# A change to a kernel

A Trainium2 kernel in Tile for eight cores. Each change is traced through the code before it is run; then its result is given, and at the end why.

## The inputs

From the reference program:

~~~python
kernel_name = 'mk_seq_preln_d1_jaxref_r2_0fa339'
~~~

The reference program's inputs, by name, type and shape, before any split over the cores:

~~~text
L0_attn_x: bfloat16 [2, 4096, 512]
L0_attn_ln_gamma: bfloat16 [512]
L0_attn_ln_beta: bfloat16 [512]
L0_attn_W_in: bfloat16 [2048, 512]
L0_attn_conv_w: bfloat16 [1024, 1, 4]
L0_attn_conv_b: bfloat16 [1024]
L0_attn_A_log: bfloat16 [1024, 16]
L0_attn_D_param: bfloat16 [1024]
L0_attn_W_xproj: bfloat16 [33, 1024]
L0_attn_W_dt: bfloat16 [1024, 33]
L0_attn_b_dt: bfloat16 [1024]
L0_attn_W_out: bfloat16 [512, 1024]
L0_ffn_cond: bfloat16 [4, 2048, 256]
L0_ffn_mask: bfloat16 [4, 2048]
L0_ffn_W_shared: bfloat16 [512, 512]
L0_ffn_W_expert: bfloat16 [512, 512]
L0_ffn_W_gate: bfloat16 [512, 7]
L0_ffn_bias: bfloat16 [512]
~~~

## The kernel

This version passes the check below.

~~~python
from concourse import mybir
import concourse.bass as bass
DT = mybir.dt
ALU = mybir.AluOpType
ACTF = mybir.ActivationFunctionType
AX = mybir.AxisListType
BF = DT.bfloat16
FP = DT.float32
T = 512
NCH = 8
NS = 16
EPS = 1e-5
CH4 = ("core_b", "hbm")
def input_shard_spec():
    return {
        "L0_attn_conv_w": (CH4, None, None),
        "L0_attn_conv_b": (CH4,),
        "L0_attn_A_log": (CH4, None),
        "L0_attn_D_param": (CH4,),
        "L0_attn_W_dt": (CH4, None),
        "L0_attn_b_dt": (CH4,),
        "L0_attn_W_xproj": (None, CH4),
        "L0_attn_W_out": (None, CH4),
    }
def kernel(tc, ins, outs):
    nc = tc.nc
    V, S, G, PE = nc.vector, nc.scalar, nc.gpsimd, nc.tensor
    x_in = ins["L0_attn_x"]
    out = outs[0]
    pid = nc.partition_id()
    b = pid // 4
    q = pid % 4
    xgd = [nc.dram_tensor(f"xgd{c}", [8, 128, 512], BF) for c in range(NCH)]
    cd = [nc.dram_tensor(f"cd{c}", [NS, T], BF) for c in range(NCH)]
    og = [nc.dram_tensor(f"og{c}", [8, 128, 512], BF) for c in range(NCH)]
    import contextlib
    with contextlib.ExitStack() as es:
        cp = es.enter_context(tc.tile_pool(name="const", bufs=1))
        pers = es.enter_context(tc.tile_pool(name="pers", bufs=1))
        wk = es.enter_context(tc.tile_pool(name="wk", bufs=2))
        sm = es.enter_context(tc.tile_pool(name="sm", bufs=4))
        ap_ = es.enter_context(tc.tile_pool(name="ap", bufs=4))
        gp = es.enter_context(tc.tile_pool(name="gp", bufs=3))
        psw = es.enter_context(tc.psum_pool(name="psw", bufs=3))
        psy = es.enter_context(tc.psum_pool(name="psy", bufs=2))
        psm = es.enter_context(tc.psum_pool(name="psm", bufs=3))
        rvd = [nc.dram_tensor(f"rvd{c}", [128, 8, 256], BF) for c in range(NCH - 1)]
        rlast = pers.tile([128, 8, 256], BF, name="rlast")
        recv = rvd + [rlast]
        g0 = [pers.tile([128, T], BF, name="g0B"), pers.tile([128, T], BF, name="g0C"), pers.tile([8, T], BF, name="g0D")]
        xpd = [nc.dram_tensor(f"xpd{c}", [8, 33, T], BF) for c in range(NCH)]
        idf = cp.tile([128, 128], FP, name="idf")
        ident = cp.tile([128, 128], BF, name="ident")
        G.memset(idf[:], 1.0)
        G.affine_select(out=idf[:], in_=idf[:], pattern=[[-1, 128]], compare_op=ALU.is_equal,
                        fill=0.0, base=0, channel_multiplier=1)
        V.tensor_copy(out=ident[:], in_=idf[:])
        dmat = cp.tile([128, 129], BF, name="dmat")
        V.memset(dmat[:], 0.0)
        V.tensor_copy(out=dmat[:, 1:129], in_=idf[:])
        V.tensor_sub(out=dmat[:, 0:128], in0=dmat[:, 0:128], in1=ident[:])
        drep = cp.tile([128, 129, NS], BF, name="drep")
        V.tensor_copy(out=drep[:], in_=dmat[:].unsqueeze(2).to_broadcast([128, 129, NS]))
        mhalf = cp.tile([128, 4], FP, name="mhalf")
        V.memset(mhalf[:], -0.5)
        ones1 = cp.tile([1, 128], BF, name="ones1")
        V.memset(ones1[:], 1.0)
        def load(shape, src, name, eng=None, dt=BF):
            t = cp.tile(shape, dt, name=name)
            (eng or nc.sync).dma_start(out=t[:], in_=src)
            return t
        def x_own_tile(t, tok):
            nc.sync.dma_start(out=t, in_=x_in[bass.ds(b, 1), tok, :].rearrange("o p f -> (o p) f"))
        def ln_tiles(xts):
            n = len(xts)
            mv = sm.tile([128, 4, 2], FP, name="mv")
            for i, xt in enumerate(xts):
                st = sm.tile([128, 6], FP, name="bst")
                V.bn_stats(out=st[:], in_=xt[:])
                V.bn_aggr(out=mv[:, i, :], in_=st[:])
            vv = sm.tile([128, 4], FP, name="vv")
            V.tensor_scalar(out=vv[:, 0:n], in0=mv[:, 0:n, 1], scalar1=1.0 + EPS, scalar2=EPS * EPS,
                            op0=ALU.mult, op1=ALU.add)
            rs = sm.tile([128, 4], FP, name="rs")
            G.tensor_tensor(out=rs[:, 0:n], in0=vv[:, 0:n], in1=mhalf[:, 0:n], op=ALU.pow)
            res = []
            for i, xt in enumerate(xts):
                xn = wk.tile([128, 512], BF, name="xn")
                V.tensor_scalar(out=xn[:], in0=xt[:], scalar1=mv[:, i, 0:1], scalar2=rs[:, i:i + 1],
                                op0=ALU.subtract, op1=ALU.mult)
                tp = psm.tile([128, 4, 128], BF, name="tp", tag="mm")
                for k in range(4):
                    PE.transpose(out=tp[:, k, :], in_=xn[:, k * 128:(k + 1) * 128], identity=ident[:])
                res.append(tp)
            return res
        x0 = [wk.tile([128, 512], BF, name="x0", tag="xt", bufs=4) for j in range(4)]
        for j in range(4):
            x_own_tile(x0[j][:], slice(j * 128, (j + 1) * 128))
        win = wk.tile([128, 4, 512], BF, name="win", tag="wnat", bufs=1)
        W_in = ins["L0_attn_W_in"]
        nc.scalar.dma_start(out=win[:, 0:2, :], in_=W_in[bass.ds(q * 256, 256), :].rearrange("(m p) k -> p m k", p=128))
        nc.scalar.dma_start(out=win[:, 2:4, :], in_=W_in[bass.ds(q * 256 + 1024, 256), :].rearrange("(m p) k -> p m k", p=128))
        gam = load([128, 4], ins["L0_attn_ln_gamma"][:].rearrange("(k p) -> p k", p=128), "gam")
        bet = load([128, 4], ins["L0_attn_ln_beta"][:].rearrange("(k p) -> p k", p=128), "bet")
        cw = load([128, 2, 4], ins["L0_attn_conv_w"][:].rearrange("(m p) o k -> p m (o k)", p=128), "cw")
        cb = load([128, 2], ins["L0_attn_conv_b"][:].rearrange("(m p) -> p m", p=128), "cb")
        al = load([128, 2, NS], ins["L0_attn_A_log"][:].rearrange("(m p) n -> p m n", p=128), "al")
        dp = load([128, 2], ins["L0_attn_D_param"][:].rearrange("(m p) -> p m", p=128), "dp")
        wdt = load([128, 2, 33], ins["L0_attn_W_dt"][:].rearrange("(m p) k -> p m k", p=128), "wdt")
        bdt = load([128, 2], ins["L0_attn_b_dt"][:].rearrange("(m p) -> p m", p=128), "bdt")
        wxp = load([33, 256], ins["L0_attn_W_xproj"][:], "wxp")
        wout = load([128, 4, 256], ins["L0_attn_W_out"][:].rearrange("(j p) d -> p j d", p=128), "wout")
        wg = load([128, 4, 7], ins["L0_ffn_W_gate"][:].rearrange("(k p) e -> p k e", p=128), "wg")
        fb = load([1, 512], ins["L0_ffn_bias"][:].rearrange("(o f) -> o f", o=1), "fb")
        def f32(src, shape, name):
            t = cp.tile(shape, FP, name=name)
            V.tensor_copy(out=t[:], in_=src)
            return t
        gamf = f32(gam[:], [128, 4], "gamf")
        cbf = f32(cb[:], [128, 2], "cbf")
        cwf = f32(cw[:], [128, 2, 4], "cwf")
        dpf = f32(dp[:], [128, 2], "dpf")
        bdtf = f32(bdt[:], [128, 2], "bdtf")
        A = cp.tile([128, 2, NS], FP, name="A")
        S.activation(A[:], al[:], ACTF.Exp)
        V.tensor_scalar(out=A[:], in0=A[:], scalar1=-1.0, scalar2=None, op0=ALU.mult)
        Ab = cp.tile([128, 2, NS], FP, name="Ab")
        V.tensor_scalar(out=Ab[:], in0=A[:], scalar1=0.001, scalar2=None, op0=ALU.mult)
        iA = cp.tile([128, 2, NS], FP, name="iA")
        V.tensor_scalar(out=iA[:], in0=A[:], scalar1=1e-8, scalar2=None, op0=ALU.add)
        V.reciprocal(out=iA[:], in_=iA[:])
        iAb = cp.tile([128, 2, NS], BF, name="iAb")
        V.tensor_copy(out=iAb[:], in_=iA[:])
        iAr = cp.tile([128, 2, NS], FP, name="iAr")
        V.tensor_copy(out=iAr[:], in_=iAb[:])
        wt = cp.tile([128, 4, 4, 128], BF, name="wt")
        biasx = cp.tile([128, 4], FP, name="biasx")
        bps = psm.tile([128, 4], FP, name="bps", tag="mm")
        for k in range(4):
            tp = psm.tile([128, 4, 128], BF, name="tp", tag="mm")
            for m in range(4):
                PE.transpose(out=tp[:, m, :], in_=win[:, m, k * 128:(k + 1) * 128], identity=ident[:])
            wraw = wk.tile([128, 4, 128], BF, name="wraw", bufs=1)
            S.copy(wraw[:], tp[:])
            V.tensor_scalar(out=wt[:, k, :, :], in0=wraw[:], scalar1=gamf[:, k:k + 1], scalar2=None, op0=ALU.mult)
            for m in range(4):
                PE.matmul(bps[:, m:m + 1], lhsT=wraw[:, m, :], rhs=bet[:, k:k + 1], start=(k == 0 and m == 0),
                          stop=(k == 3 and m == 3), skip_group_check=True)
        V.tensor_copy(out=biasx[:], in_=bps[:])
        cdg = cp.tile([128, 2, 4, 128], BF, name="cdg")
        idg = cp.tile([128, 2, NS, 128], BF, name="idg")
        for m in range(2):
            for k in range(4):
                V.tensor_scalar(out=cdg[:, m, k, :], in0=ident[:], scalar1=cwf[:, m, k:k + 1], scalar2=None, op0=ALU.mult)
        wxT = cp.tile([128, 2, 33], BF, name="wxT")
        tp = psm.tile([128, 2, 34], BF, name="tpx", tag="mm")
        for m in range(2):
            PE.transpose(out=tp[:, m, 0:33], in_=wxp[:, m * 128:(m + 1) * 128], identity=ident[0:33, 0:33])
        V.tensor_copy(out=wxT[:], in_=tp[:, :, 0:33])
        selF = cp.tile([128, NS], FP, name="selF")
        V.tensor_reduce(out=selF[:], in_=idf[:].rearrange("p (r n) -> p n r", n=NS), axis=AX.X, op=ALU.add)
        bp2 = cp.tile([128, 2], FP, name="bp2")
        V.tensor_reduce(out=bp2[:], in_=idf[:].rearrange("p (h r) -> p h r", h=2), axis=AX.X, op=ALU.add)
        b82 = cp.tile([8, 2], FP, name="b82")
        V.tensor_reduce(out=b82[:], in_=idf[0:8, 0:8].rearrange("p (h r) -> p h r", h=2), axis=AX.X, op=ALU.add)
        pm = cp.tile([128, 1], FP, name="pm")
        V.tensor_copy(out=pm[:], in_=bp2[:, bass.ds(b, 1)])
        pm8 = cp.tile([8, 1], FP, name="pm8")
        V.tensor_copy(out=pm8[:], in_=b82[:, bass.ds(b, 1)])
        sel = cp.tile([128, NS], BF, name="sel")
        V.tensor_scalar(out=sel[:], in0=selF[:], scalar1=pm[:, 0:1], scalar2=None, op0=ALU.mult)
        wdB = cp.tile([128, 2, 128], BF, name="wdB")
        wdC = cp.tile([128, 2, 128], BF, name="wdC")
        wd0 = cp.tile([8, 2, 128], BF, name="wd0")
        for m in range(2):
            for o, dst in ((1, wdB), (17, wdC)):
                rep = wk.tile([128, 8, NS], BF, name="rep", bufs=1)
                V.tensor_copy(out=rep[:], in_=wdt[:, m, o:o + NS].unsqueeze(1).to_broadcast([128, 8, NS]))
                tp = psm.tile([128, 128], BF, name="tpw", tag="mm")
                PE.transpose(out=tp[:], in_=rep[:].rearrange("p r n -> p (r n)"), identity=ident[:])
                V.tensor_scalar(out=dst[:, m, :], in0=tp[:], scalar1=pm[:, 0:1], scalar2=None, op0=ALU.mult)
            rep0 = wk.tile([128, 8], BF, name="rep0")
            V.tensor_copy(out=rep0[:], in_=wdt[:, m, 0:1].to_broadcast([128, 8]))
            tp = psm.tile([8, 128], BF, name="tpw0", tag="mm")
            PE.transpose(out=tp[:], in_=rep0[:], identity=ident[:])
            V.tensor_scalar(out=wd0[:, m, :], in0=tp[:], scalar1=pm8[:, 0:1], scalar2=None, op0=ALU.mult)
        iAT = cp.tile([NS, 2, 128], BF, name="iAT")
        for m in range(2):
            tp = psm.tile([NS, 128], BF, name="tpi", tag="mm")
            PE.transpose(out=tp[:], in_=iAb[:, m, :], identity=ident[:])
            V.tensor_copy(out=iAT[:, m, :], in_=tp[:])
        woT = cp.tile([128, 2, 512], BF, name="woT")
        wsT = cp.tile([128, 4, 512], BF, name="wsT")
        weT = cp.tile([128, 4, 512], BF, name="weT")
        carry = [cp.tile([128, NS], BF, name=f"carry{m}") for m in range(2)]
        def late_weights():
            for m in range(2):
                for n in range(NS):
                    G.tensor_scalar(out=idg[:, m, n, :], in0=ident[:], scalar1=iAr[:, m, n:n + 1], scalar2=0.0,
                                    op0=ALU.mult, op1=ALU.add)
        def ffn_weights():
            for m in range(2):
                tp = psm.tile([128, 4, 128], BF, name="tp", tag="mm")
                for j in range(4):
                    PE.transpose(out=tp[:, j, :], in_=wout[:, j, m * 128:(m + 1) * 128], identity=ident[:])
                S.copy(woT[:, m, :], tp[:].rearrange("p a b -> p (a b)"))
                yield
            for nm, dst in (("L0_ffn_W_shared", wsT), ("L0_ffn_W_expert", weT)):
                src = wk.tile([128, 4, 512], BF, name="wffn", tag="wnat", bufs=1)
                nc.sync.dma_start(out=src[:], in_=ins[nm][:].rearrange("(j p) k -> p j k", p=128))
                for k in range(4):
                    tp = psm.tile([128, 4, 128], BF, name="tp", tag="mm")
                    for j in range(4):
                        PE.transpose(out=tp[:, j, :], in_=src[:, j, k * 128:(k + 1) * 128], identity=ident[:])
                    S.copy(dst[:, k, :], tp[:].rearrange("p a b -> p (a b)"))
                    yield
        cc = es.enter_context(tc.collective(
            replica_groups=[list(range(8))],
            shared_outs=[t[:] for t in recv + g0 + xgd[1:] + xpd[1:] + og], sems=4 * NCH))
        sems = cc.sems
        st = [dict() for _ in range(NCH)]
        def fe0(c):
            d = st[c]
            xt = wk.tile([128, 512], BF, name="xt", tag="xt", bufs=4)
            nc.sync.dma_start(out=xt[:], in_=x_in[bass.ds(b, 1), bass.ds(q * 128 + c * T, 128), :].rearrange("o p f -> (o p) f"))
            yield
            (tp,) = ln_tiles([xt])
            snd = wk.tile([128, 512], BF, name="xsnd", bufs=1)
            S.copy(snd[:], tp[:].rearrange("p a b -> p (a b)"))
            yield
            n = cc.remote_dma_broadcast_einops(xgd[c][:], snd[:], remote_sem=sems[4 * c], repeat="R p f -> S R p f")
            cc.wait_inc(sems[4 * c], n, acquire=[xgd[c][:]])
            xnT = wk.tile([128, 4, 4, 128], BF, name="xnT", bufs=2)
            nc.sync.dma_start(out=xnT[:].rearrange("p j k t -> p j (k t)"),
                              in_=xgd[c][bass.ds(b * 4, 4)].rearrange("j p f -> p j f"))
            d["xnT"] = xnT
            yield
        def fe1(c):
            d = st[c]
            xnT = d["xnT"]
            xpre = wk.tile([128, 2, T + 3], BF, name="xpre", bufs=2)
            d["xpre"] = xpre
            if c == 0:
                V.memset(xpre[:, :, 0:3], 0.0)
            else:
                G.tensor_copy(out=xpre[:, :, 0:3], in_=st[c - 1]["xpre"][:, :, T:T + 3])
            for m in range(2):
                ps = psm.tile([128, T], FP, name="ps_in", tag="mm")
                for k in range(4):
                    PE.matmul(ps[:], lhsT=wt[:, k, m, :], rhs=xnT[:, :, k, :], start=(k == 0), stop=(k == 3))
                S.activation(xpre[:, m, 3:T + 3], ps[:], ACTF.Identity, bias=biasx[:, m:m + 1])
                yield
            xs = wk.tile([128, 2, T], BF, name="xs", bufs=3)
            zs = wk.tile([128, 2, T], BF, name="zs", bufs=3)
            d["xs"], d["zs"] = xs, zs
            for m in range(2):
                ps = psm.tile([128, T], FP, name="ps_cv", tag="mm")
                for k in range(4):
                    PE.matmul(ps[:], lhsT=cdg[:, m, k, :], rhs=xpre[:, m, k:k + T], start=(k == 0), stop=(k == 3))
                S.activation(xs[:, m, :], ps[:], ACTF.Silu, bias=cbf[:, m:m + 1])
            for m in range(2):
                ps = psm.tile([128, T], FP, name="ps_z", tag="mm")
                for k in range(4):
                    PE.matmul(ps[:], lhsT=wt[:, k, 2 + m, :], rhs=xnT[:, :, k, :], start=(k == 0), stop=(k == 3))
                S.activation(zs[:, m, :], ps[:], ACTF.Silu, bias=biasx[:, 2 + m:3 + m])
            yield
            ps = psm.tile([33, T], FP, name="ps_xp", tag="mm")
            for m in range(2):
                PE.matmul(ps[:], lhsT=wxT[:, m, :], rhs=xs[:, m, :], start=(m == 0), stop=(m == 1))
            xpb = wk.tile([33, T], BF, name="xpb", bufs=1)
            S.copy(xpb[:], ps[:])
            sem = sems[4 * c + 1]
            if c == 0:
                d["g"] = g0
                n = 0
                for t, lo, hi in ((g0[0], 1, 17), (g0[1], 17, 33), (g0[2], 0, 1)):
                    n += cc.remote_dma_broadcast_einops(t[:], xpb[lo:hi, :], remote_sem=sem, repeat="R p f -> S (R p) f")
                cc.wait_inc(sem, n, acquire=[t[:] for t in g0])
            else:
                n = cc.remote_dma_broadcast_einops(xpd[c][:], xpb[:], remote_sem=sem, repeat="R p f -> S R p f")
                cc.wait_inc(sem, n, acquire=[xpd[c][:]])
                gb = wk.tile([128, T], BF, name="gb")
                gc = wk.tile([128, T], BF, name="gc")
                gd = wk.tile([8, T], BF, name="gd")
                d["g"] = [gb, gc, gd]
                for r in range(8):
                    nc.sync.dma_start(out=gb[r * 16:r * 16 + 16, :], in_=xpd[c][r, 1:17, :])
                    nc.sync.dma_start(out=gc[r * 16:r * 16 + 16, :], in_=xpd[c][r, 17:33, :])
                nc.sync.dma_start(out=gd[:], in_=xpd[c][:, 0, :])
            yield
            tp = psm.tile([128, 4, 2, 128], BF, name="tp_xT", tag="mm")
            for i in range(4):
                for m in range(2):
                    PE.transpose(out=tp[:, i, m, :], in_=xs[:, m, i * 128:(i + 1) * 128], identity=ident[:])
            xT = wk.tile([128, 4, 2, 128], BF, name="xT", bufs=3)
            S.copy(xT[:], tp[:])
            d["xT"] = xT
            yield
        def fe2(c):
            d = st[c]
            gB, gC, gD = d["g"]
            psc = psm.tile([NS, T], FP, name="ps_c", tag="mm")
            PE.matmul(psc[:], lhsT=sel[:], rhs=gC[:], start=True, stop=True)
            crow = wk.tile([NS, T], BF, name="crow", bufs=1)
            S.copy(crow[:], psc[:])
            nc.sync.dma_start(out=cd[c][:], in_=crow[:])
            d["crow"] = crow
            yield
            dtt = wk.tile([128, 2, T], FP, name="dtt")
            d["dt"] = dtt
            for m in range(2):
                ps = psm.tile([128, T], FP, name="ps_dt", tag="mm")
                PE.matmul(ps[:], lhsT=wdB[:, m, :], rhs=gB[:], start=True, stop=False)
                PE.matmul(ps[:], lhsT=wdC[:, m, :], rhs=gC[:], start=False, stop=False)
                PE.matmul(ps[:], lhsT=wd0[:, m, :], rhs=gD[:], start=False, stop=True)
                S.activation(dtt[:, m, :], ps[:], ACTF.Softplus, bias=bdtf[:, m:m + 1])
            yield
            psb = psm.tile([128, 4, NS], FP, name="ps_bt", tag="mm")
            for i in range(4):
                PE.matmul(psb[:, i, :], lhsT=gB[:, i * 128:(i + 1) * 128], rhs=sel[:], start=True, stop=True,
                          skip_group_check=True)
            bT = wk.tile([128, 4, NS], BF, name="bT")
            V.tensor_copy(out=bT[:], in_=psb[:])
            bd = wk.tile([128, 4, 129, NS], BF, name="bd")
            d["bd"] = bd
            for i in range(4):
                V.tensor_tensor(out=bd[:, i], in0=drep[:], in1=bT[:, i, :].unsqueeze(1).to_broadcast([128, 129, NS]), op=ALU.mult)
                yield
            psb2 = psm.tile([NS, T], FP, name="ps_b", tag="mm")
            PE.matmul(psb2[:], lhsT=sel[:], rhs=gB[:], start=True, stop=True)
            cbp = wk.tile([NS, T], BF, name="cbp", bufs=1)
            V.tensor_tensor(out=cbp[:], in0=psb2[:], in1=crow[:], op=ALU.mult)
            xg = wk.tile([128, 2, T], BF, name="xg")
            d["xg"] = xg
            yield
            for m in range(2):
                ps = psm.tile([128, T], FP, name="ps_g", tag="mm")
                PE.matmul(ps[:], lhsT=iAT[:, m, :], rhs=cbp[:], start=True, stop=True)
                V.scalar_tensor_tensor(out=xg[:, m, :], in0=ps[:], scalar=dpf[:, m:m + 1], in1=d["xs"][:, m, :],
                                       op0=ALU.add, op1=ALU.mult)
                yield
        def load_cbc(c, ng):
            t = wk.tile([128, 4, T], BF, name="cbc", bufs=4)
            nc.sync.dma_start(out=t[:].rearrange("p n t -> p (n t)"),
                              in_=cd[c][ng * 4:ng * 4 + 4, :].rearrange("n t -> (n t)").partition_broadcast(128))
            st[c].setdefault("cbc", {})[ng] = t
        def scan(c, step):
            d = st[c]
            yz = wk.tile([128, 2, T], BF, name="yz")
            d["yz"] = yz
            for m in range(2):
                yp = psy.tile([128, T], FP, name="yp")
                for ng in range(4):
                    if m == 0 and c == 0:
                        load_cbc(c, ng)
                    if m == 1 and c + 1 < NCH:
                        pass
                    gt = gp.tile([128, 4, T], BF, name="gt")
                    for k in range(4):
                        n = ng * 4 + k
                        wp = psw.tile([128, T], FP, name="wp")
                        for i in range(4):
                            w = 129 if i < 3 else 128
                            PE.matmul(wp[:, i * 128:i * 128 + w], lhsT=d["xT"][:, i, m, :], rhs=d["bd"][:, i, 0:w, n],
                                      start=(i == 0), stop=(i == 3 and c == 0), skip_group_check=True)
                        if c > 0:
                            p = st[c - 1]
                            PE.matmul(wp[:, 0:1], lhsT=p["xT"][:, 3, m, :], rhs=p["bd"][:, 3, 128:129, n],
                                      start=False, stop=True, skip_group_check=True)
                        a = ap_.tile([128, T], FP, name="a")
                        S.activation(a[:], d["dt"][:, m, :], ACTF.Exp, scale=A[:, m, n:n + 1], bias=Ab[:, m, n:n + 1])
                        V.tensor_tensor_scan(out=gt[:, k, :], data0=wp[:], data1=a[:],
                                             initial=(0.0 if c == 0 else carry[m][:, n:n + 1]), op0=ALU.add, op1=ALU.mult)
                        step()
                    if c < NCH - 1:
                        G.tensor_copy(out=carry[m][:, ng * 4:ng * 4 + 4], in_=gt[:, :, T - 1])
                    cg = gp.tile([128, 4, T], BF, name="cg", bufs=2)
                    G.tensor_tensor(out=cg[:], in0=gt[:], in1=d["cbc"][ng][:], op=ALU.mult)
                    for k in range(4):
                        n = ng * 4 + k
                        PE.matmul(yp[:], lhsT=idg[:, m, n, :], rhs=cg[:, k, :], start=(n == 0), stop=False)
                PE.matmul(yp[:], lhsT=ident[:], rhs=d["xg"][:, m, :], start=False, stop=True)
                V.tensor_tensor(out=yz[:, m, :], in0=yp[:], in1=d["zs"][:, m, :], op=ALU.mult)
            if c + 1 < NCH:
                for ng in range(4):
                    load_cbc(c + 1, ng)
        def be1(c):
            d = st[c]
            snd = wk.tile([128, 8, 4, 64], BF, name="snd", bufs=1)
            for j in range(4):
                ps = psm.tile([128, T], FP, name="ps_o", tag="mm")
                for m in range(2):
                    PE.matmul(ps[:], lhsT=woT[:, m, j * 128:(j + 1) * 128], rhs=d["yz"][:, m, :], start=(m == 0), stop=(m == 1))
                S.copy(snd[:, :, j, :], ps[:].rearrange("p (s t) -> p s t", s=8))
                yield
            n = cc.remote_dma_broadcast_einops(recv[c][:], snd[:].rearrange("p s j t -> p s (j t)"), remote_sem=sems[4 * c + 2],
                                               rearrange="R p S f -> S p R f")
            cc.wait_inc(sems[4 * c + 2], n, acquire=[recv[c][:]])
            yield
        def be2(c):
            xr = wk.tile([128, 512], BF, name="xr", bufs=1)
            for h in range(2):
                nc.sync.dma_start(out=xr[h * 64:(h + 1) * 64, :], in_=x_in[h, bass.ds(pid * 64 + c * T, 64), :])
            yield
            ps = psm.tile([128, 512], FP, name="ps_x2", tag="mm")
            PE.matmul(ps[:], lhsT=ident[:], rhs=xr[:], start=True, stop=False, skip_group_check=True)
            if c < NCH - 1:
                rt = wk.tile([128, 8, 256], BF, name="rt", bufs=1)
                nc.sync.dma_start(out=rt[:], in_=recv[c][:])
            else:
                rt = rlast
            rv = rt[:].rearrange("p r (j t) -> p r j t", j=4)
            for h in range(2):
                for r in range(4):
                    for j in range(4):
                        PE.matmul(ps[h * 64:(h + 1) * 64, j * 128:(j + 1) * 128], lhsT=rv[:, h * 4 + r, j, :], rhs=ident[:],
                                  start=False, stop=(h == 1 and r == 3 and j == 3), skip_group_check=True)
            x2 = wk.tile([128, 512], BF, name="x2")
            s1 = sm.tile([128, 1], FP, name="s1")
            S.activation(x2[:], ps[:], ACTF.Identity, accum_out=s1[:])
            nmu = sm.tile([128, 1], FP, name="nmu")
            G.tensor_scalar(out=nmu[:], in0=s1[:], scalar1=-1.0 / 512, scalar2=0.0, op0=ALU.mult, op1=ALU.add)
            jk = wk.tile([128, 512], BF, name="jk", bufs=1)
            s2 = sm.tile([128, 1], FP, name="s2")
            S.activation(jk[:], ps[:], ACTF.Square, bias=nmu[:], accum_out=s2[:])
            vv = sm.tile([128, 1], FP, name="vv2")
            G.tensor_scalar(out=vv[:], in0=s2[:], scalar1=1.0 / 512, scalar2=EPS, op0=ALU.mult, op1=ALU.add)
            rs = sm.tile([128, 1], FP, name="rs2")
            G.tensor_tensor(out=rs[:], in0=vv[:], in1=mhalf[:, 0:1], op=ALU.pow)
            nb = sm.tile([128, 1], FP, name="nb")
            G.tensor_tensor(out=nb[:], in0=rs[:], in1=nmu[:], op=ALU.mult)
            yield
            xf = wk.tile([128, 512], BF, name="xf", bufs=1)
            S.activation(xf[:], ps[:], ACTF.Identity, bias=nb[:], scale=rs[:])
            tp = psm.tile([128, 4, 128], BF, name="tp", tag="mm")
            for k in range(4):
                PE.transpose(out=tp[:, k, :], in_=xf[:, k * 128:(k + 1) * 128], identity=ident[:])
            xfT = wk.tile([128, 4, 128], BF, name="xfT", bufs=1)
            S.copy(xfT[:], tp[:])
            yield
            pg = psm.tile([128, 7], FP, name="ps_gate", tag="mm")
            for k in range(4):
                PE.matmul(pg[:], lhsT=xfT[:, k, :], rhs=wg[:, k, :], start=(k == 0), stop=(k == 3))
            lg = sm.tile([128, 8], FP, name="lg")
            V.memset(lg[:, 7:8], -3.0e38)
            V.tensor_copy(out=lg[:, 0:7], in_=pg[:])
            m8 = sm.tile([128, 8], FP, name="m8")
            V.max(out=m8[:], in_=lg[:])
            nm = sm.tile([128, 1], FP, name="nm")
            V.tensor_scalar(out=nm[:], in0=m8[:, 0:1], scalar1=-1.0, scalar2=None, op0=ALU.mult)
            e2 = sm.tile([128, 2], FP, name="e2")
            S.activation(e2[:], m8[:, 0:2], ACTF.Exp, bias=nm[:])
            den = sm.tile([128, 1], FP, name="den")
            V.tensor_add(out=den[:], in0=e2[:, 0:1], in1=e2[:, 1:2])
            V.reciprocal(out=den[:], in_=den[:])
            ew = sm.tile([128, 2], FP, name="ew")
            V.tensor_scalar(out=ew[:], in0=e2[:], scalar1=den[:, 0:1], scalar2=None, op0=ALU.mult)
            wsum = sm.tile([128, 1], FP, name="wsum")
            V.tensor_add(out=wsum[:], in0=ew[:, 0:1], in1=ew[:, 1:2])
            yield
            p1 = psm.tile([128, 512], FP, name="ps_sh", tag="mm")
            for k in range(4):
                PE.matmul(p1[:], lhsT=xfT[:, k, :], rhs=wsT[:, k, :], start=(k == 0), stop=False)
            PE.matmul(p1[:], lhsT=ones1[:], rhs=fb[:], start=False, stop=False)
            PE.matmul(p1[:], lhsT=ident[:], rhs=x2[:], start=False, stop=True)
            sh = wk.tile([128, 512], FP, name="sh", bufs=1)
            S.copy(sh[:], p1[:])
            p2 = psm.tile([128, 512], FP, name="ps_ex", tag="mm")
            for k in range(4):
                PE.matmul(p2[:], lhsT=xfT[:, k, :], rhs=weT[:, k, :], start=(k == 0), stop=(k == 3))
            ot = wk.tile([128, 512], BF, name="ot")
            V.scalar_tensor_tensor(out=ot[:], in0=p2[:], scalar=wsum[:, 0:1], in1=sh[:], op0=ALU.mult, op1=ALU.add)
            yield
            n = cc.remote_dma_broadcast_einops(og[c][:], ot[:], remote_sem=sems[4 * c + 3], repeat="R p f -> S R p f")
            cc.wait_inc(sems[4 * c + 3], n, acquire=[og[c][:]])
            for h in range(2):
                nc.sync.dma_start(out=out[h, c * T:(c + 1) * T, :].rearrange("(r p) f -> r p f", r=8),
                                  in_=og[c][:, h * 64:(h + 1) * 64, :])
            yield
        def run(g):
            for _ in g:
                pass
        tps = ln_tiles(x0)
        xnT0 = wk.tile([128, 4, 4, 128], BF, name="xnT", bufs=2)
        for j in range(4):
            S.copy(xnT0[:, j], tps[j][:])
        st[0]["xnT"] = xnT0
        run(fe1(0))
        late_weights()
        run(fe0(1))
        run(fe2(0))
        run(fe1(1))
        run(fe0(2))
        for c in range(NCH):
            bg = []
            if c == 0:
                bg.append(ffn_weights())
            if c > 0:
                bg.append(be1(c - 1))
            if c + 1 < NCH:
                bg.append(fe2(c + 1))
            if c + 2 < NCH:
                bg.append(fe1(c + 2))
            if c > 0:
                bg.append(be2(c - 1))
            if c + 3 < NCH:
                bg.append(fe0(c + 3))
            def step():
                while bg:
                    try:
                        next(bg[0])
                        return
                    except StopIteration:
                        bg.pop(0)
            scan(c, step)
            while bg:
                step()
        run(be1(NCH - 1))
        run(be2(NCH - 1))
~~~

## The check

Each version is built for the chip and then run in the instruction-level simulator with its race detector on. The run must end, and the outputs must be finite and agree with the reference within bounds. A version can fail by a data race, a semaphore race, a deadlock, NaN or inf, wrong values, a read of memory that it has not written, or a refusal by the build. The simulator fills memory that was never written with NaN and refuses most reads of bytes that still belong to an earlier tile. Tile gives a tile its slot at its first write; tiles of one tag take their slots in the order in which the code first writes them, while other ready work may be reordered; a deadlock over slots is found when the kernel is built.

## Change 1, to the kernel above

~~~diff
--- before.py
+++ after.py
@@ -39,14 +39,13 @@
         pers = es.enter_context(tc.tile_pool(name="pers", bufs=1))
         wk = es.enter_context(tc.tile_pool(name="wk", bufs=2))
         sm = es.enter_context(tc.tile_pool(name="sm", bufs=4))
-        ap_ = es.enter_context(tc.tile_pool(name="ap", bufs=4))
+        ap_ = es.enter_context(tc.tile_pool(name="ap", bufs=7))
         gp = es.enter_context(tc.tile_pool(name="gp", bufs=3))
         psw = es.enter_context(tc.psum_pool(name="psw", bufs=3))
         psy = es.enter_context(tc.psum_pool(name="psy", bufs=2))
         psm = es.enter_context(tc.psum_pool(name="psm", bufs=3))
-        rvd = [nc.dram_tensor(f"rvd{c}", [128, 8, 256], BF) for c in range(NCH - 1)]
-        rlast = pers.tile([128, 8, 256], BF, name="rlast")
-        recv = rvd + [rlast]
+        rvd = [nc.dram_tensor(f"rvd{c}", [128, 8, 256], BF) for c in range(NCH)]
+        recv = rvd
         g0 = [pers.tile([128, T], BF, name="g0B"), pers.tile([128, T], BF, name="g0C"), pers.tile([8, T], BF, name="g0D")]
         xpd = [nc.dram_tensor(f"xpd{c}", [8, 33, T], BF) for c in range(NCH)]
         idf = cp.tile([128, 128], FP, name="idf")
@@ -196,8 +195,7 @@
         def late_weights():
             for m in range(2):
                 for n in range(NS):
-                    G.tensor_scalar(out=idg[:, m, n, :], in0=ident[:], scalar1=iAr[:, m, n:n + 1], scalar2=0.0,
-                                    op0=ALU.mult, op1=ALU.add)
+                    V.tensor_scalar(out=idg[:, m, n, :], in0=ident[:], scalar1=iAr[:, m, n:n + 1], scalar2=None, op0=ALU.mult)
         def ffn_weights():
             for m in range(2):
                 tp = psm.tile([128, 4, 128], BF, name="tp", tag="mm")
@@ -225,9 +223,9 @@
             nc.sync.dma_start(out=xt[:], in_=x_in[bass.ds(b, 1), bass.ds(q * 128 + c * T, 128), :].rearrange("o p f -> (o p) f"))
             yield
             (tp,) = ln_tiles([xt])
+            yield
             snd = wk.tile([128, 512], BF, name="xsnd", bufs=1)
             S.copy(snd[:], tp[:].rearrange("p a b -> p (a b)"))
-            yield
             n = cc.remote_dma_broadcast_einops(xgd[c][:], snd[:], remote_sem=sems[4 * c], repeat="R p f -> S R p f")
             cc.wait_inc(sems[4 * c], n, acquire=[xgd[c][:]])
             xnT = wk.tile([128, 4, 4, 128], BF, name="xnT", bufs=2)
@@ -235,7 +233,7 @@
                               in_=xgd[c][bass.ds(b * 4, 4)].rearrange("j p f -> p j f"))
             d["xnT"] = xnT
             yield
-        def fe1(c):
+        def in_proj_x(c):
             d = st[c]
             xnT = d["xnT"]
             xpre = wk.tile([128, 2, T + 3], BF, name="xpre", bufs=2)
@@ -243,30 +241,76 @@
             if c == 0:
                 V.memset(xpre[:, :, 0:3], 0.0)
             else:
-                G.tensor_copy(out=xpre[:, :, 0:3], in_=st[c - 1]["xpre"][:, :, T:T + 3])
+                S.copy(xpre[:, :, 0:3], st[c - 1]["xpre"][:, :, T:T + 3])
             for m in range(2):
                 ps = psm.tile([128, T], FP, name="ps_in", tag="mm")
                 for k in range(4):
                     PE.matmul(ps[:], lhsT=wt[:, k, m, :], rhs=xnT[:, :, k, :], start=(k == 0), stop=(k == 3))
+                yield
                 S.activation(xpre[:, m, 3:T + 3], ps[:], ACTF.Identity, bias=biasx[:, m:m + 1])
-                yield
-            xs = wk.tile([128, 2, T], BF, name="xs", bufs=3)
-            zs = wk.tile([128, 2, T], BF, name="zs", bufs=3)
-            d["xs"], d["zs"] = xs, zs
-            for m in range(2):
-                ps = psm.tile([128, T], FP, name="ps_cv", tag="mm")
-                for k in range(4):
-                    PE.matmul(ps[:], lhsT=cdg[:, m, k, :], rhs=xpre[:, m, k:k + T], start=(k == 0), stop=(k == 3))
-                S.activation(xs[:, m, :], ps[:], ACTF.Silu, bias=cbf[:, m:m + 1])
-            for m in range(2):
-                ps = psm.tile([128, T], FP, name="ps_z", tag="mm")
-                for k in range(4):
-                    PE.matmul(ps[:], lhsT=wt[:, k, 2 + m, :], rhs=xnT[:, :, k, :], start=(k == 0), stop=(k == 3))
-                S.activation(zs[:, m, :], ps[:], ACTF.Silu, bias=biasx[:, 2 + m:3 + m])
-            yield
+            yield
+        def act_group(c1, c2):
+            jobs = []
+            if c1 is not None:
+                d1 = st[c1]
+                dtt = wk.tile([128, 2, T], FP, name="dtt")
+                d1["dt"] = dtt
+                gB, gC, gD = d1["g"]
+                def mk_dt(m):
+                    def pe():
+                        ps = psm.tile([128, T], FP, name="ps_dt", tag="mm")
+                        PE.matmul(ps[:], lhsT=wdB[:, m, :], rhs=gB[:], start=True, stop=False)
+                        PE.matmul(ps[:], lhsT=wdC[:, m, :], rhs=gC[:], start=False, stop=False)
+                        PE.matmul(ps[:], lhsT=wd0[:, m, :], rhs=gD[:], start=False, stop=True)
+                        return ps
+                    def act(ps):
+                        S.activation(dtt[:, m, :], ps[:], ACTF.Softplus, bias=bdtf[:, m:m + 1])
+                        V.tensor_scalar(out=dtt[:, m, :], in0=dtt[:, m, :], scalar1=0.001, scalar2=None, op0=ALU.add)
+                    return pe, act
+                jobs += [mk_dt(0), mk_dt(1)]
+            if c2 is not None:
+                d2 = st[c2]
+                xs = wk.tile([128, 2, T], BF, name="xs", bufs=3)
+                zs = wk.tile([128, 2, T], BF, name="zs", bufs=4)
+                d2["xs"], d2["zs"] = xs, zs
+                def mk_cv(m):
+                    def pe():
+                        ps = psm.tile([128, T], FP, name="ps_cv", tag="mm")
+                        for k in range(4):
+                            PE.matmul(ps[:], lhsT=cdg[:, m, k, :], rhs=d2["xpre"][:, m, k:k + T], start=(k == 0), stop=(k == 3))
+                        return ps
+                    def act(ps):
+                        S.activation(xs[:, m, :], ps[:], ACTF.Silu, bias=cbf[:, m:m + 1])
+                    return pe, act
+                def mk_z(m):
+                    def pe():
+                        ps = psm.tile([128, T], FP, name="ps_z", tag="mm")
+                        for k in range(4):
+                            PE.matmul(ps[:], lhsT=wt[:, k, 2 + m, :], rhs=d2["xnT"][:, :, k, :], start=(k == 0), stop=(k == 3))
+                        return ps
+                    def act(ps):
+                        S.activation(zs[:, m, :], ps[:], ACTF.Silu, bias=biasx[:, 2 + m:3 + m])
+                    return pe, act
+                jobs += [mk_cv(0), mk_cv(1), mk_z(0), mk_z(1)]
+            fl = []
+            na = 0
+            for i, (pe, act) in enumerate(jobs):
+                fl.append(pe())
+                if len(fl) - na == 3:
+                    jobs[na][1](fl[na])
+                    na += 1
+                yield "hold" if na else None
+            while na < len(jobs):
+                jobs[na][1](fl[na])
+                na += 1
+            yield
+        def xproj(c):
+            d = st[c]
+            xs = d["xs"]
             ps = psm.tile([33, T], FP, name="ps_xp", tag="mm")
             for m in range(2):
                 PE.matmul(ps[:], lhsT=wxT[:, m, :], rhs=xs[:, m, :], start=(m == 0), stop=(m == 1))
+            yield
             xpb = wk.tile([33, T], BF, name="xpb", bufs=1)
             S.copy(xpb[:], ps[:])
             sem = sems[4 * c + 1]
@@ -292,6 +336,7 @@
             for i in range(4):
                 for m in range(2):
                     PE.transpose(out=tp[:, i, m, :], in_=xs[:, m, i * 128:(i + 1) * 128], identity=ident[:])
+            yield
             xT = wk.tile([128, 4, 2, 128], BF, name="xT", bufs=3)
             S.copy(xT[:], tp[:])
             d["xT"] = xT
@@ -301,33 +346,24 @@
             gB, gC, gD = d["g"]
             psc = psm.tile([NS, T], FP, name="ps_c", tag="mm")
             PE.matmul(psc[:], lhsT=sel[:], rhs=gC[:], start=True, stop=True)
-            crow = wk.tile([NS, T], BF, name="crow", bufs=1)
-            S.copy(crow[:], psc[:])
-            nc.sync.dma_start(out=cd[c][:], in_=crow[:])
-            d["crow"] = crow
-            yield
-            dtt = wk.tile([128, 2, T], FP, name="dtt")
-            d["dt"] = dtt
-            for m in range(2):
-                ps = psm.tile([128, T], FP, name="ps_dt", tag="mm")
-                PE.matmul(ps[:], lhsT=wdB[:, m, :], rhs=gB[:], start=True, stop=False)
-                PE.matmul(ps[:], lhsT=wdC[:, m, :], rhs=gC[:], start=False, stop=False)
-                PE.matmul(ps[:], lhsT=wd0[:, m, :], rhs=gD[:], start=False, stop=True)
-                S.activation(dtt[:, m, :], ps[:], ACTF.Softplus, bias=bdtf[:, m:m + 1])
-            yield
             psb = psm.tile([128, 4, NS], FP, name="ps_bt", tag="mm")
             for i in range(4):
                 PE.matmul(psb[:, i, :], lhsT=gB[:, i * 128:(i + 1) * 128], rhs=sel[:], start=True, stop=True,
                           skip_group_check=True)
+            yield
+            crow = wk.tile([NS, T], BF, name="crow", bufs=1)
+            S.copy(crow[:], psc[:])
+            nc.sync.dma_start(out=cd[c][:], in_=crow[:])
             bT = wk.tile([128, 4, NS], BF, name="bT")
             V.tensor_copy(out=bT[:], in_=psb[:])
+            psb2 = psm.tile([NS, T], FP, name="ps_b", tag="mm")
+            PE.matmul(psb2[:], lhsT=sel[:], rhs=gB[:], start=True, stop=True)
+            yield
             bd = wk.tile([128, 4, 129, NS], BF, name="bd")
             d["bd"] = bd
             for i in range(4):
                 V.tensor_tensor(out=bd[:, i], in0=drep[:], in1=bT[:, i, :].unsqueeze(1).to_broadcast([128, 129, NS]), op=ALU.mult)
                 yield
-            psb2 = psm.tile([NS, T], FP, name="ps_b", tag="mm")
-            PE.matmul(psb2[:], lhsT=sel[:], rhs=gB[:], start=True, stop=True)
             cbp = wk.tile([NS, T], BF, name="cbp", bufs=1)
             V.tensor_tensor(out=cbp[:], in0=psb2[:], in1=crow[:], op=ALU.mult)
             xg = wk.tile([128, 2, T], BF, name="xg")
@@ -336,54 +372,67 @@
             for m in range(2):
                 ps = psm.tile([128, T], FP, name="ps_g", tag="mm")
                 PE.matmul(ps[:], lhsT=iAT[:, m, :], rhs=cbp[:], start=True, stop=True)
+                yield
                 V.scalar_tensor_tensor(out=xg[:, m, :], in0=ps[:], scalar=dpf[:, m:m + 1], in1=d["xs"][:, m, :],
                                        op0=ALU.add, op1=ALU.mult)
-                yield
         def load_cbc(c, ng):
-            t = wk.tile([128, 4, T], BF, name="cbc", bufs=4)
+            t = wk.tile([128, 4, T], BF, name="cbc", bufs=3)
             nc.sync.dma_start(out=t[:].rearrange("p n t -> p (n t)"),
                               in_=cd[c][ng * 4:ng * 4 + 4, :].rearrange("n t -> (n t)").partition_broadcast(128))
             st[c].setdefault("cbc", {})[ng] = t
-        def scan(c, step):
-            d = st[c]
-            yz = wk.tile([128, 2, T], BF, name="yz")
-            d["yz"] = yz
-            for m in range(2):
-                yp = psy.tile([128, T], FP, name="yp")
-                for ng in range(4):
-                    if m == 0 and c == 0:
-                        load_cbc(c, ng)
-                    if m == 1 and c + 1 < NCH:
-                        pass
-                    gt = gp.tile([128, 4, T], BF, name="gt")
-                    for k in range(4):
-                        n = ng * 4 + k
-                        wp = psw.tile([128, T], FP, name="wp")
-                        for i in range(4):
-                            w = 129 if i < 3 else 128
-                            PE.matmul(wp[:, i * 128:i * 128 + w], lhsT=d["xT"][:, i, m, :], rhs=d["bd"][:, i, 0:w, n],
-                                      start=(i == 0), stop=(i == 3 and c == 0), skip_group_check=True)
-                        if c > 0:
-                            p = st[c - 1]
-                            PE.matmul(wp[:, 0:1], lhsT=p["xT"][:, 3, m, :], rhs=p["bd"][:, 3, 128:129, n],
-                                      start=False, stop=True, skip_group_check=True)
-                        a = ap_.tile([128, T], FP, name="a")
-                        S.activation(a[:], d["dt"][:, m, :], ACTF.Exp, scale=A[:, m, n:n + 1], bias=Ab[:, m, n:n + 1])
-                        V.tensor_tensor_scan(out=gt[:, k, :], data0=wp[:], data1=a[:],
-                                             initial=(0.0 if c == 0 else carry[m][:, n:n + 1]), op0=ALU.add, op1=ALU.mult)
-                        step()
-                    if c < NCH - 1:
-                        G.tensor_copy(out=carry[m][:, ng * 4:ng * 4 + 4], in_=gt[:, :, T - 1])
-                    cg = gp.tile([128, 4, T], BF, name="cg", bufs=2)
-                    G.tensor_tensor(out=cg[:], in0=gt[:], in1=d["cbc"][ng][:], op=ALU.mult)
-                    for k in range(4):
-                        n = ng * 4 + k
-                        PE.matmul(yp[:], lhsT=idg[:, m, n, :], rhs=cg[:, k, :], start=(n == 0), stop=False)
+        SL = [(c, ng, m, k) for c in range(NCH) for ng in range(4) for m in range(2) for k in range(4)]
+        NSL = len(SL)
+        LA, LW, LAG = 6, 2, 8
+        at, wps, gts, cgs = {}, {}, {}, {}
+        def emit_a(s):
+            c, ng, m, k = SL[s]
+            n = ng * 4 + k
+            a = ap_.tile([128, T], FP, name="a")
+            S.activation(a[:], st[c]["dt"][:, m, :], ACTF.Exp, scale=A[:, m, n:n + 1])
+            at[s] = a
+        def emit_w(s):
+            c, ng, m, k = SL[s]
+            n = ng * 4 + k
+            d = st[c]
+            wp = psw.tile([128, T], FP, name="wp")
+            for i in range(4):
+                w = 129 if i < 3 else 128
+                PE.matmul(wp[:, i * 128:i * 128 + w], lhsT=d["xT"][:, i, m, :], rhs=d["bd"][:, i, 0:w, n],
+                          start=(i == 0), stop=(i == 3 and c == 0), skip_group_check=True)
+            if c > 0:
+                p = st[c - 1]
+                PE.matmul(wp[:, 0:1], lhsT=p["xT"][:, 3, m, :], rhs=p["bd"][:, 3, 128:129, n],
+                          start=False, stop=True, skip_group_check=True)
+            wps[s] = wp
+        def emit_scan(s):
+            c, ng, m, k = SL[s]
+            n = ng * 4 + k
+            g = s // 4
+            if k == 0:
+                gts[g] = gp.tile([128, 4, T], BF, name="gt")
+            gt = gts[g]
+            V.tensor_tensor_scan(out=gt[:, k, :], data0=wps.pop(s)[:], data1=at.pop(s)[:],
+                                 initial=(0.0 if c == 0 else carry[m][:, n:n + 1]), op0=ALU.add, op1=ALU.mult)
+            if k == 3:
+                if c < NCH - 1:
+                    G.tensor_copy(out=carry[m][:, ng * 4:ng * 4 + 4], in_=gt[:, :, T - 1])
+                cg = gp.tile([128, 4, T], BF, name="cg", bufs=2)
+                G.tensor_tensor(out=cg[:], in0=gt[:], in1=st[c]["cbc"][ng][:], op=ALU.mult)
+                cgs[g] = cg
+                del gts[g]
+        def emit_y(s):
+            c, ng, m, k = SL[s]
+            n = ng * 4 + k
+            d = st[c]
+            if n == 0:
+                d[("yp", m)] = psy.tile([128, T], FP, name=f"yp{m}", bufs=1)
+                if m == 0:
+                    d["yz"] = wk.tile([128, 2, T], BF, name="yz")
+            yp = d[("yp", m)]
+            PE.matmul(yp[:], lhsT=idg[:, m, n, :], rhs=cgs[s // 4][:, k, :], start=(n == 0), stop=False)
+            if n == NS - 1:
                 PE.matmul(yp[:], lhsT=ident[:], rhs=d["xg"][:, m, :], start=False, stop=True)
-                V.tensor_tensor(out=yz[:, m, :], in0=yp[:], in1=d["zs"][:, m, :], op=ALU.mult)
-            if c + 1 < NCH:
-                for ng in range(4):
-                    load_cbc(c + 1, ng)
+                V.tensor_tensor(out=d["yz"][:, m, :], in0=yp[:], in1=d["zs"][:, m, :], op=ALU.mult)
         def be1(c):
             d = st[c]
             snd = wk.tile([128, 8, 4, 64], BF, name="snd", bufs=1)
@@ -404,11 +453,8 @@
             yield
             ps = psm.tile([128, 512], FP, name="ps_x2", tag="mm")
             PE.matmul(ps[:], lhsT=ident[:], rhs=xr[:], start=True, stop=False, skip_group_check=True)
-            if c < NCH - 1:
-                rt = wk.tile([128, 8, 256], BF, name="rt", bufs=1)
-                nc.sync.dma_start(out=rt[:], in_=recv[c][:])
-            else:
-                rt = rlast
+            rt = wk.tile([128, 8, 256], BF, name="rt", bufs=1)
+            nc.sync.dma_start(out=rt[:], in_=recv[c][:])
             rv = rt[:].rearrange("p r (j t) -> p r j t", j=4)
             for h in range(2):
                 for r in range(4):
@@ -480,40 +526,70 @@
         def run(g):
             for _ in g:
                 pass
+        es.enter_context(tc.manual_schedule(engines={mybir.EngineType.PE, mybir.EngineType.Activation,
+                                                     mybir.EngineType.DVE, mybir.EngineType.Pool}))
         tps = ln_tiles(x0)
         xnT0 = wk.tile([128, 4, 4, 128], BF, name="xnT", bufs=2)
         for j in range(4):
             S.copy(xnT0[:, j], tps[j][:])
         st[0]["xnT"] = xnT0
-        run(fe1(0))
+        run(in_proj_x(0))
+        run(act_group(None, 0))
+        run(xproj(0))
         late_weights()
         run(fe0(1))
         run(fe2(0))
-        run(fe1(1))
+        for ng in range(3):
+            load_cbc(0, ng)
+        run(in_proj_x(1))
+        run(act_group(0, 1))
+        run(xproj(1))
         run(fe0(2))
+        def chain(*gs):
+            for g in gs:
+                if g is not None:
+                    yield from g
+        next_a = next_w = 0
         for c in range(NCH):
-            bg = []
-            if c == 0:
-                bg.append(ffn_weights())
-            if c > 0:
-                bg.append(be1(c - 1))
-            if c + 1 < NCH:
-                bg.append(fe2(c + 1))
-            if c + 2 < NCH:
-                bg.append(fe1(c + 2))
-            if c > 0:
-                bg.append(be2(c - 1))
-            if c + 3 < NCH:
-                bg.append(fe0(c + 3))
-            def step():
-                while bg:
-                    try:
-                        next(bg[0])
-                        return
-                    except StopIteration:
-                        bg.pop(0)
-            scan(c, step)
-            while bg:
-                step()
+            p1 = c + 1 < NCH
+            p2 = c + 2 < NCH
+            bg = chain(ffn_weights() if c == 0 else None,
+                       fe2(c + 1) if p1 else None,
+                       in_proj_x(c + 2) if p2 else None,
+                       be1(c - 1) if c > 0 else None,
+                       act_group(c + 1 if p1 else None, c + 2 if p2 else None) if p1 else None,
+                       xproj(c + 2) if p2 else None,
+                       be2(c - 1) if c > 0 else None,
+                       fe0(c + 3) if c + 3 < NCH else None)
+            hold = False
+            done = False
+            for j in range(32):
+                s = c * 32 + j
+                while next_w < NSL and next_w <= s + LW and (next_w // 32 == c or j >= 32 - LW):
+                    emit_w(next_w)
+                    next_w += 1
+                if not hold or next_a <= s:
+                    while next_a < NSL and next_a <= s + LA:
+                        emit_a(next_a)
+                        next_a += 1
+                for _ in range(2 if j % 2 else 1):
+                    if not done:
+                        try:
+                            hold = next(bg) == "hold"
+                        except StopIteration:
+                            done = True
+                            hold = False
+                emit_scan(s)
+                if j % 8 == 7:
+                    nxt = c * 4 + j // 8 + 3
+                    if nxt < NCH * 4:
+                        load_cbc(nxt // 4, nxt % 4)
+                if s >= LAG:
+                    emit_y(s - LAG)
+            if not done:
+                print("bg left over", c)
+                run(bg)
+        for s in range(NSL - LAG, NSL):
+            emit_y(s)
         run(be1(NCH - 1))
         run(be2(NCH - 1))
~~~

### Trace

1. Hunks in order.
   - `ap_` goes from 4 to 7 buffers. `rlast` is dropped, and `recv` becomes eight DRAM tensors.
   - `late_weights` moves from Pool to DVE.
   - `fe0` moves a yield.
   - `fe1` splits into `in_proj_x`, `act_group` and `xproj`. The halo copy moves to ACT, `zs` gets 4 buffers, and 0.001 is added to `dtt`.
   - `fe2` loses its dt part and reorders its PSUM tiles (tag "mm", 3 slots).
   - `cbc` goes to 3 buffers.
   - `scan` becomes `emit_a`, `emit_w`, `emit_scan` and `emit_y`. `yp0` and `yp1` get one buffer each.
   - `be2` always loads `rt` from DRAM.
   - The driver enters `tc.manual_schedule` for PE, Activation, DVE and Pool, and interleaves a `chain` with the slots.
   - `bd` (pool default, 2) and `xT` (3) keep their counts.

2. Space. Per partition, `ap_` adds 3·2048 = 6144 bytes and `zs` adds 2048. `rlast` gives back 4096 and `cbc` gives back 4096. The net is 0. PSUM holds 3 (`psw`) + 2 (`yp0`, `yp1`) + 3 (`psm`) = 8 banks, the number the Trainium skill gives on its PSUM page. Space is closed.

3. Arithmetic. The old exponent was A·dt + 0.001·A. The new one is A·(dt + 0.001), through `scalar1=0.001 ... op0=ALU.add`. These are equal. The new slot order (ng, m, k) keeps each `yp{m}` accumulating n = 0..15 in its own bank. `carry[m]` for n is rewritten after the four scans of that group have read it. Closed.

4. Engine legality. `late_weights` on DVE reads SBUF with a [128,1] FP scalar. The halo copy on ACT is SBUF to SBUF. Pool's operands in `emit_scan` are `gt`, `cbc`, `cg` and `carry`, all in SBUF. Closed.

5. Are the background items emitted before their consumers? Calls per pair of slots are 1 + 2, so 48 per chunk. Yields:
   - `ffn_weights` 10, `fe2` 9, `in_proj_x` 3, `be1` 5
   - `act_group` 7, `xproj` 4, `be2` 6, `fe0` 3

   Chunk 0 needs 36 and a middle chunk 37. `act_group` ends near call 29 in chunk 0 (j = 19) and near call 24 in a middle chunk (j = 15). `emit_a` first needs the next chunk's `dt` at j = 26. The crow DMA comes at call 12 (j = 7) in chunk 0, and `load_cbc` of the next chunk's group 0 at j = 15. Closed.

6. Short rings under program order.
   - `a`: slots s..s+6 are live before scan s, which is 7 in 7 buffers.
   - `wp`: s..s+2, 3 in 3.
   - `cbc`: group g+3 is loaded after both Pool reads of group g at j = 3 and j = 7.
   - `act_group`: three PSUM tiles are open before `if len(fl) - na == 3` evacuates the first.

   All of these close.

7. `cg` has 2 buffers. At s = 4g+3 Pool writes `cg` of group g, and only afterwards is `emit_y(s - LAG)` issued, the last reader of group g−2. Does that lock? PE's work before that y needs scan s−1 and earlier Pool results, none of them behind the blocked Pool write. So Pool waits while PE goes on, and the slot comes free. Closed, since the fixed order is per engine.

8. `ln_tiles(x0)` opens four `tp` tiles on three slots before any `S.copy`. PE waits at the fourth for the ACT copy of `tps[0]`. That copy depends only on the first transposes. Closed the same way.

9. `bd` has 2 slots: bd(0) in one, bd(1) in the other, the latter written during chunk 0. In chunk 1 (c = 1) the chain starts with `fe2(2)`. Its third call runs `bd = wk.tile([128, 4, 129, NS], BF, name="bd")` and the first `V.tensor_tensor(out=bd[:, i], ...)`. Calls 2 and 3 fall at j = 1, so this DVE instruction precedes `emit_scan(33)`. bd(2) needs the slot of bd(0). Who still reads bd(0)?

10. `emit_w` for every slot of chunk 1 executes `rhs=p["bd"][:, 3, 128:129, n]` with `p = st[c - 1]` = st[0]. The last of these is slot 63, emitted at j = 29. The slot of bd(0) is therefore not free until PE has run w(63).
    - At j = 1 PE has been given w up to 35.
    - w(36) takes the `wp` slot of w(33), which scan 33 frees.
    - Scan 33 is on DVE behind the write of bd(2).
    - That write waits for w(63), which is behind w(36) on PE.

    The cycle is: DVE write of bd(2) → release of bd(0) → PE w(63) → PE w(36) → `wp` slot → DVE scan 33 → behind the write of bd(2).

11. Could something break it? Before the change the same tile counts held, and `fe2(c + 1)` was likewise issued inside scan c. DVE was then left to the scheduler, which could run ready scans ahead of the blocked `bd` write. `tc.manual_schedule` now lists `mybir.EngineType.DVE`, and that freedom is gone if the name means what it says. The printed code does not show its body. The look-ahead design, with hand-ordered `emit_*` calls, only makes sense with program order. No other copy of the boundary column is made, so the read really is of bd(0).

12. `xT` has 3 slots and the same shape of fault. In chunk 1 `xproj(3)` writes xT(3) over xT(0), while `lhsT=p["xT"][:, 3, m, :]` reads xT(0) up to w(63). `xproj(3)`'s copy sits on ACT near calls 27 to 28, about j = 18. Later `a` tiles are behind it, so scans past the look-ahead starve. It is a second cycle, reached later.

13. Other lifetimes.
    - `xpre`: the slot of c is taken by c+2, after conv(c) and the halo copy for c+1.
    - `xnT`: c+3 over c+1, after `act_group` has used c+1.
    - `zs`: c+2 over c−2, whose last `emit_y` is 8 slots into chunk c−1.
    - `dtt`: c+1 over c−1, after all `a` of c−1.

    All close. Semaphore indices `4*c`..`4*c+3` are unchanged.

14. Weighing. Values, space and emission order hold. The `bd` ring of step 10 blocks on every schedule that keeps DVE and PE in program order. It comes first, at the start of chunk 1, ahead of the `xT` ring. It is a cycle over slots, so the build should find it as a deadlock. The residual doubt is the unseen body of `manual_schedule`.

Verdict before the run: it deadlocks (chance of passing: 8 in 100).

### Result

The version deadlocked.

~~~text
concourse.bass_interp.DeadlockException: Deadlock detected!
Tile bd_1231 (needed by I-1232, InstTensorTensor from kernel.py::365) is waiting for a slot of tag 'bd' (without tag= or offset=, a tile's tag is its name) of pool 'wk' (bufs=2); all of that tag's slots are held by bd_511, bd_826.
Tile a_1241 (needed by I-1242, InstActivation from kernel.py::391) is waiting for a slot of tag 'a' (without tag= or offset=, a tile's tag is its name) of pool 'ap' (bufs=7); all of that tag's slots are held by a_1147, a_1159, a_1169, a_1179, a_1189, a_1204, a_1222.
Tile wp_1235 (needed by I-1236, InstMatmult from kernel.py::400) is waiting for a slot of tag 'wp' (without tag= or offset=, a tile's tag is its name) of pool 'psw' (bufs=3); all of that tag's slots are held by wp_1183, wp_1198, wp_1216.
Tile cbc_1329 (needed by I-1330, InstDMACopy from kernel.py::380) is waiting for a slot of tag 'cbc' (without tag= or offset=, a tile's tag is its name) of pool 'wk' (bufs=3); all of that tag's slots are held by cbc_1111, cbc_1195, cbc_940.
If the tiles on a line above must be live at the same time, raise bufs= for their tag or give some of them another tag.
Core 0, ins I-1233, InstTensorScalarPtr from kernel.py::414 deadlocked waiting for instruction I-1232, InstTensorTensor from kernel.py::365 to start in instruction I-1233
Core 0, ins I-1237, InstMatmult from kernel.py::400 deadlocked waiting for instruction I-1236, InstMatmult from kernel.py::400 to start in instruction I-1237
Core 0, ins I-1238, InstMatmult from kernel.py::400 deadlocked waiting for instruction I-1236, InstMatmult from kernel.py::400 to start in instruction I-1238
Core 0, ins I-1240, InstMatmult from kernel.py::404 deadlocked waiting for instruction I-1236, InstMatmult from kernel.py::400 to start in instruction I-1240
Core 0, ins I-1240, InstMatmult from kernel.py::404 deadlocked waiting for instruction I-1238, InstMatmult from kernel.py::400 to start in instruction I-1240
[cut]
~~~

## Trying a fix

Steps 9 and 10 found this: bd_1231 waits while bd_511 and bd_826 hold both slots, and wp_1235 waits behind it. Step 12's `xT` ring is mended too. Recounting also finds `xg` rewritten at j = 5 before its j = 7 reader, and `be1` reading `yz` too early in chunks 6 and 7.

~~~diff
--- before.py
+++ after.py
@@ -333,4 +333,7 @@
                 nc.sync.dma_start(out=gd[:], in_=xpd[c][:, 0, :])
             yield
+        def x_tr(c):
+            d = st[c]
+            xs = d["xs"]
             tp = psm.tile([128, 4, 2, 128], BF, name="tp_xT", tag="mm")
             for i in range(4):
@@ -365,4 +368,7 @@
                 V.tensor_tensor(out=bd[:, i], in0=drep[:], in1=bT[:, i, :].unsqueeze(1).to_broadcast([128, 129, NS]), op=ALU.mult)
                 yield
+            bl = wk.tile([128, NS], BF, name="bl", bufs=3)
+            V.tensor_copy(out=bl[:], in_=bd[:, 3, 128, :])
+            d["bl"] = bl
             cbp = wk.tile([NS, T], BF, name="cbp", bufs=1)
             V.tensor_tensor(out=cbp[:], in0=psb2[:], in1=crow[:], op=ALU.mult)
@@ -402,5 +408,5 @@
             if c > 0:
                 p = st[c - 1]
-                PE.matmul(wp[:, 0:1], lhsT=p["xT"][:, 3, m, :], rhs=p["bd"][:, 3, 128:129, n],
+                PE.matmul(wp[:, 0:1], lhsT=p["xT"][:, 3, m, :], rhs=p["bl"][:, n:n + 1],
                           start=False, stop=True, skip_group_check=True)
             wps[s] = wp
@@ -537,4 +543,5 @@
         run(act_group(None, 0))
         run(xproj(0))
+        run(x_tr(0))
         late_weights()
         run(fe0(1))
@@ -550,4 +557,7 @@
                 if g is not None:
                     yield from g
+        def idle(n):
+            for _ in range(n):
+                yield
         next_a = next_w = 0
         for c in range(NCH):
@@ -555,6 +565,7 @@
             p2 = c + 2 < NCH
             bg = chain(ffn_weights() if c == 0 else None,
+                       x_tr(c + 1) if p1 else None,
+                       in_proj_x(c + 2) if p2 else idle(3 if p1 else 12),
                        fe2(c + 1) if p1 else None,
-                       in_proj_x(c + 2) if p2 else None,
                        be1(c - 1) if c > 0 else None,
                        act_group(c + 1 if p1 else None, c + 2 if p2 else None) if p1 else None,
~~~

The boundary column gets its own three small tiles, so `bd` is free after its own chunk. Transposing one chunk later frees `xT`. In chunks 1 to 6 `xg` is now written at call 14 (j = 9), and `be1` starts at j = 8 or later. Chunk 0 still needs 36 calls and a middle one 37, of 48. The new tiles take 96 bytes per partition in a nearly full SBUF. A miscounted ring or that space total is the remaining risk. Chance of passing: 80 in 100.

The patched version passed the check.

The run confirms that, with all six edits together, the build no longer locks and the values agree; the patched version was not run on a chip. It cures the fault. No run tests the `bl`, `x_tr` and `idle` hunks alone, so their separate need is not proven. `fe2` now starts five background calls later, so the next chunk's `bd` is prepared later. The counts 3 and 12 in `idle` are tied to `LAG = 8`.

## Why change 1 failed

A slot is reused only after its last reader, and a queue in program order cannot pass a blocked instruction. The first half is in the message's slot lines, the second in `manual_schedule` and in the wait of the DVE scan on the write ahead of it. Before change 1 neither DVE nor PE was under `manual_schedule`, so ready scans could go ahead of the blocked write.

On a chip. The build stops while the instructions are being ordered, so no program exists and nothing reaches a chip.

The trace in hindsight. Steps 9 and 10 decided it. The guess in step 11, that `manual_schedule` keeps program order on DVE, is settled by I-1233 waiting for I-1232.

Step 14's claim that values and emission order hold is false, and so is the "Closed" of step 5, which checked only chunk 0 and a middle chunk. `emit_y` completes the two halves of the previous chunk's `yz` at j = 3 and j = 7. In chunk 7 the chain starts with `be1(6)` at j = 0, and in chunk 6 `be1(5)` starts at call 10, j = 6, so both issue matmuls on parts of `yz` not yet written. This fault was never run by itself. In the patched version `be1(6)` starts at call 13, j = 8, and `be1(5)` at call 15, j = 9.

Step 13 left out `xg` (2 buffers). In chunk 1 the first write of xg(2) comes at call 9, j = 5, over xg(0). Its last reader, y(31), comes at j = 7, behind w(40), which needs scan 37, and that scan is behind the write. In the patched version the write moves to call 14, j = 9. This cycle too was never run by itself.

The second ring, in step 12, is sound by the code but not run. The patched version lacks it: `x_tr(c + 1)` writes xT(3) in chunk 2, after w(63).

To carry over. When engines are put under a fixed program order, find for each ring the last reader of the slot a write reuses, reads from the previous chunk included, and check that this reader is not issued later behind work that the blocked write holds back. Count the first and last chunks too: in the last ones, missing background items move the others earlier.
